# Gated cross-attention layers, ternary feed-forward and a routed mixture of experts

A Trainium2 kernel in raw Bass, and a series of changes to it. Each change is traced through the code, then its result is given.

The kernel runs 128 attention units (64 per layer). PE computes `scores` six steps ahead of `turn`, DVE takes the masked maximum in `mask_max`, ACT does `exp`, the pool normalises, and PE transposes the probabilities and multiplies them with the values in `mix`. Projections, norms, the feed-forward and the router are jobs that `PLAN` and `AFTER` insert into PE's steps; `PLACE` gives each a PSUM bank and a count on that bank's `job_free` semaphore. Scores, transposes, mixes and jobs use separate PSUM banks, some of which change hands between phases. Every engine runs its own instruction stream, and counting semaphores such as `scored`, `maxed`, `copied0`, `mixed` and `job_done` order them.

## The inputs

The reference program's inputs, by name, type and shape:

~~~text
x: float32 [2, 256, 128]
ctx_1024: float32 [2, 512, 128]
mask_1x1xSxS2_bk0: bool [1, 1, 256, 512]
mask_BxSxS2_bk1: bool [2, 256, 512]
g_xattn: float32 [2]
g_ffn: float32 [2]
L0_xattn_Wq: float32 [128, 128]
L0_xattn_bq: float32 [128]
L0_xattn_Wk: float32 [128, 128]
L0_xattn_bk: float32 [128]
L0_xattn_Wv: float32 [128, 128]
L0_xattn_bv: float32 [128]
L0_xattn_Wo: float32 [128, 128]
L0_xattn_bo: float32 [128]
L0_ffn_weight: float32 [128, 128]
L1_xattn_W_Q: float32 [1024, 128]
L1_xattn_b_Q: float32 [1024]
L1_xattn_W_K: float32 [1024, 128]
L1_xattn_b_K: float32 [1024]
L1_xattn_W_V: float32 [1024, 128]
L1_xattn_b_V: float32 [1024]
L1_xattn_W_out: float32 [128, 1024]
L1_xattn_b_out: float32 [128]
L1_ffn_Wg: float32 [128, 32]
L1_ffn_W1: float32 [32, 128, 64]
L1_ffn_W2: float32 [32, 64, 128]
L1_ffn_W3: float32 [32, 128, 64]
L1_ffn_Ws1: float32 [128, 128]
L1_ffn_Ws2: float32 [128, 128]
L1_ffn_Ws3: float32 [128, 128]
~~~

## The kernel

This version passes the check below. Parts that the changes do not touch are left out, as marked.

~~~python
import concourse.bass as bass
from concourse import mybir
from contextlib import ExitStack
F32 = mybir.dt.float32
F32R = mybir.dt.float32r
BF16 = mybir.dt.bfloat16
U8 = mybir.dt.uint8
ALU = mybir.AluOpType
ACT = mybir.ActivationFunctionType
X = mybir.AxisListType.X
P = 128
B, SQ, SK = 2, 256, 512
TOK = B * SQ
NT = TOK // P
NC = B * SK // P
NQ = SQ // P
NK = SK // P
LN_EPS = 1e-5
COL, NCOLS = {}, 0
for _name, _n in (("bq0", 1), ("bk0", 1), ("bq00", 1), ("bk00", 1), ("bq1", 8), ("bk1", 8), ("gates", 4), ("lo_k", 1), ("lo_q", 1),
                  ("neg_half", 4), ("bv0", 1), ("bv1", 8)):
    COL[_name], NCOLS = slice(NCOLS, NCOLS + _n), NCOLS + _n
FAR = 1.7e38
EXPERTS, HID, TOP = 32, 64, 4
CAP = 4 * TOK * TOP // EXPERTS
PAIRS = EXPERTS // 2
HALVES = PAIRS + 1
LEAD = 6
NS, NP, NCOL = 3, 6, 8
NV = 4
NV1 = 3
NKQ = 3
class Block:
    def __init__(self, m, layer, b, g, first):
        self.m, self.layer, self.b, self.g, self.first = m, layer, b, g, first
        self.heads, self.width, self.depth = ((4, 32, 8), (2, 64, 64))[layer]
        self.groups = (4, 8)[layer]
        self.units = self.heads * NQ
        self.end = first + self.units
        last = layer == 1 and b == B - 1 and g == self.groups - 1
        self.mix_at = self.end + (1 if last else (2, 3)[layer])
        late = layer == 1 and b == B - 1 and g >= self.groups - 2
        self.copy_at = self.mix_at + (2 if layer == 1 and not late else 1)
        self.out_at = self.copy_at + (0 if last else 1)
def make_blocks():
    blocks, first = [], 0
    for layer in range(2):
        for b in range(B):
            for g in range((4, 8)[layer]):
                blocks.append(Block(len(blocks), layer, b, g, first))
                first = blocks[-1].end
    return blocks
BLOCKS = make_blocks()
TOTAL = BLOCKS[-1].end
EXPERTS_AT = TOTAL - 1
QUADS = PAIRS // 2
STEPS = QUADS + 1
LN01_AT = 6
L1_AT = BLOCKS[8].first
Y_DONE = {(k.layer, k.b): k.out_at + 1 for k in BLOCKS if k.g == k.groups - 1}
LATE_JOBS = {"ln": 7, "logits": 8, "rank": 14, "turn_gate": 15}
LATE_ROUTER = {3: (0, 1), 5: (3,), 9: (6,), 10: (8, 9, 10), 13: (12,)}
HIDDEN_AT = {e: (e,) for e in range(2 * STEPS)}
HIDDEN_AT.update({STEPS: (), STEPS + 1: (STEPS,), STEPS + 2: (STEPS + 1,), STEPS + 3: (STEPS + 2, STEPS + 3)})
def make_plan():
    before = [("k", 0), ("kn", 0), ("ln", 0, 0), ("q", 0), ("qn", 0)]
    plan = {1: [("v0", 0)]}
    for k in BLOCKS[8:]:
        early = 1 if k.m == 10 else 0
        plan.setdefault(k.first - early - (13 if k.g or k.b else 15), []).append(("k", k.m))
        plan.setdefault(k.first - early - (11 if k.g or k.b else 12), []).append(("q", k.m))
    for n, name in enumerate(("kn", "qn", "v0")):
        plan.setdefault(LN01_AT + 7 + n, []).append((name, 1))
    for two in range(8):
        for half in range(2):
            plan.setdefault(BLOCKS[8 + 2 * two].first - 4 + 4 * half, []).append(("v1", two, half))
    plan.setdefault(18, []).append(("turn_fw",))
    plan.setdefault(LN01_AT + 5, []).append(("ln", 0, 1))
    for k in (BLOCKS[3], BLOCKS[7]):
        plan.setdefault(k.out_at, []).append(("out", k.b))
    for b in range(B):
        for o, job in ((1, ("turn_x", b)), (3, ("rotate", b)), (7, ("turn_xq", b)), (9, ("ffn", b)),
                       (14, ("ln", 2, b))):
            plan.setdefault(Y_DONE[0, b] + o, []).append(job)
    after = {}
    for o, name in ((4, "ln"), (6, "logits"), (12, "rank"), (14, "turn_gate")):
        for b in range(B):
            job = (name, 3, b) if name == "ln" else (name, b)
            if b:
                after.setdefault(LATE_JOBS[name], []).append(job)
            else:
                plan.setdefault(Y_DONE[1, b] + o, []).append(job)
    order = before + [j for t in sorted(plan) for j in plan[t]] + [j for o in sorted(after) for j in after[o]]
    number = {j: n for n, j in enumerate(order)}
    last = [j for o in after for j in after[o]]
    place, count = {}, [0, 0, 0]
    for j in order:
        i = 2 if j == ("logits", 1) else 1 if j in last else number[j] % 2
        place[j] = (i, count[i])
        count[i] += 1
    highs, count = {}, 0
    for j in order:
        if j[0] in ("k", "q", "kn", "qn"):
            count += 1
            highs[j] = count
    after = {o: tuple(js) for o, js in after.items()}
    return before, plan, after, number, place, highs
BEFORE, PLAN, AFTER, NUMBER, PLACE, HIGHS = make_plan()
MORE_ON_ACT = (36, 46, 48, 68, 70, 78, 80, 102, 110, 112)
GATE_SLOTS = 4
RING = 3
LAG = 3
WEIGHTS_AT = dict(zip((88, 90, 92, 94, 96, 98, 106, 107, 109, 110, 112, 113, 115, 116, 118, 119, 122, 123, 124, 125, 126, 127), range(22)))
WEIGHTS_LATER = {0: (22,), 1: (23, 24), 2: (25, 26)}
def on_act(u):
    return u % 2 == 1 or u in MORE_ON_ACT
SPLIT_AT = dict(zip((22, 32, 42, 49, 54, 58, 62, 66, 70, 74, 77, 80),
                    [("ctx", 0), ("ctx", 1)] + [("w1", g) for g in range(8)] + [("ctx", 2), ("ctx", 3)]))
EXPERT_PIECES = (slice(0, 6), slice(6, 12), slice(12, HALVES))
PIECES_FROM = 14
VALUES_AT = {4: (0, (0, 1, 2, 3)), 20: (1, (0,)), 22: (1, (1,)), 29: (1, (2,)), 37: (1, (3,))}
def mixes(k):
    return k.b + 1 if k.layer == 0 else k.m - 5
def turns_of_stack0(m):
    return m // 4 + (1 if m % 4 else 0)
def turns_of_stack(m):
    return (m - 8) // NKQ + 1
def turn_home(u):
    return u % 3 if u < L1_AT else u % 2
def copies_before(i, u):
    return (u - i + 2) // 3
def unit(u):
    k = [k for k in BLOCKS if k.first <= u < k.end][0]
    return (k, *divmod(u - k.first, NQ))
def build(nc, a, out):
    ctx = ExitStack()
    with ctx:
        def sb(name, shape, dt=F32):
            return ctx.enter_context(nc.sbuf_tensor(name, shape, dt))
        def sem(name):
            return ctx.enter_context(nc.semaphore(name))
        bank = [ctx.enter_context(nc.psum_tensor(f"bank{i}", [P, 512], F32)) for i in range(8)]
        score_bank = bank[0:2]
        turn_bank = bank[2:4]
        mix_bank, y_bank = bank[4], bank[7]
        turn_bank0 = [bank[2], bank[3], bank[7]]
        job_banks = bank[5:8]
        u_bank, v_bank, moe_bank = (bank[0], bank[2]), (bank[1], bank[3], bank[5]), (bank[4], bank[7])
        ident = sb("ident", [P, P])
        had = sb("had", [P, P])
        cols = sb("cols", [P, NCOLS])
        lo_k, lo_q = cols[:, COL["lo_k"]], cols[:, COL["lo_q"]]
        gates = cols[:, COL["gates"]]
        bq00, bk00 = cols[:, COL["bq00"]], cols[:, COL["bk00"]]
        bq0, bk0, bv0, bq1, bk1, bv1 = (cols[:, COL[n]] for n in ("bq0", "bk0", "bv0", "bq1", "bk1", "bv1"))
        neg_half = cols[:, COL["neg_half"]]
        tanh_g = sb("tanh_g", [P, 4])
        warm = sb("warm", [P, 1])
        x_sb = sb("x_sb", [P, NT, P])
# ... lines 160 to 167 left out
        tmp = sb("tmp", [P, NQ, P])
        masked = sb("masked", [P, NS, SK])
        probs = sb("probs", [P, NP, SK])
        neg_max = sb("neg_max", [P, NCOL])
# ... lines 172 to 231 left out
        def w1_part(n, g):
            return (w1_early if g < 4 else w1_late)[:, g % 4, n, :, :]
        def w1_values(n, g):
            return (w1_early if g < 4 else w1_late)[:, g % 4:g % 4 + 2, n, 2, :]
# ... lines 236 to 247 left out
        def expert_step(low, which, d):
            if d < QUADS:
                return homes[3 * d + which][:, 256 * low:256 * low + 256]
            c = 256 * (which % 2) + 128 * low
            return homes[3 * d + which // 2][:, c:c + 128]
        def expert_part(low, which, p):
            d, i = divmod(p, 2)
            return expert_step(low, which, d)[:, i * P:(i + 1) * P]
# ... lines 256 to 268 left out
        scored = sem("scored")
        maxed = sem("maxed")
        exped = sem("exped")
        recipped = sem("recipped")
        normed = sem("normed")
        turned = sem("turned")
        copied = [sem("copied0"), sem("copied1")]
        copied0 = [sem(f"copied0_{i}") for i in range(3)]
        mixed = sem("mixed")
        mix_copied = sem("mix_copied")
        projected_out = sem("projected_out")
        job_done = sem("job_done")
        job_free = [sem("job_free0"), sem("job_free1"), sem("logits_free")]
        half_done = sem("half_done")
        high_ready = sem("high_ready")
        split_step = sem("split_step")
        ctx_split = sem("ctx_split")
        k_staged = [sem("k_staged0"), sem("k_staged1")]
        q_staged = [sem("q_staged0"), sem("q_staged1")]
        stacked0 = [sem(f"stacked0_{i}") for i in range(4)]
        val_ready = sem("val_ready")
        w1_split = sem("w1_split")
        x1_high_ready = sem("x1_high_ready")
        k_stacked = [sem(f"k_stacked{i}") for i in range(NKQ)]
        q_stacked = [sem(f"q_stacked{i}") for i in range(NKQ)]
# ... lines 294 to 316 left out
        BY_DVE, BY_POOL = ((0, 0), (3, 1)), ((0, 1), (2, 0), (2, 1), (3, 0))
        LN = {(0, 0): 0, (0, 1): 1, (1, 0): 2, (2, 0): 3, (1, 1): 4, (2, 1): 5, (3, 0): 6, (3, 1): 7}
        def ln_tiles(n, b):
            return range(NQ * b, NQ * b + NQ)
        def normed_rows(n, b):
            return (xn_ready, NQ * (BY_DVE.index((n, b)) + 1)) if (n, b) in BY_DVE else (xn_by_pool, NQ * (BY_POOL.index((n, b)) + 1))
        def gated(e):
            return e + 1 - (e + 1) // STEPS
        def jobs_done(groups):
            return 1 + max(n for j, n in NUMBER.items() if (j[0] in ("k", "q") and j[1] - 16 in groups)
                           or (j[0] == "v1" and 2 * j[1] - 8 in groups))
        def freed(job):
            return job_free[PLACE[job][0]], PLACE[job][1] + 1
        staged_k = nc.dram_tensor("staged_k", (B, P, 4, SK), F32R, kind="Internal").ap()
        staged_gate = nc.dram_tensor("staged_gate", (B, PAIRS, 2, SQ), F32, kind="Internal").ap()
        staged_q = nc.dram_tensor("staged_q", (B, P, 4, SQ), F32R, kind="Internal").ap()
        block = ctx.enter_context(nc.Block())
        @block.sync
        def _(sp):
# ... lines 336 to 345 left out
            def stage_k0(b):
                sp.wait_ge(*freed(("kn", b)))
                for low, src in ((0, k1_high[:, b, :]), (1, k1_low[:, b, :])):
                    sp.dma_start(staged_k[b, :, low::2, :].bitcast(F32),
                                 src.bitcast(F32).unsqueeze(1).to_broadcast([P, 2, SK])).then_inc(k_staged[b], 16)
            def stage_q0(b):
                sp.wait_ge(*freed(("qn", b)))
                for low in range(2):
                    sp.dma_start(staged_q[b, :, 2 * low:2 * low + 2, :].bitcast(F32),
                                 q1_split[:, b, low, :].bitcast(F32).unsqueeze(1).to_broadcast([P, 2, SQ])).then_inc(q_staged[b], 16)
# ... lines 356 to 388 left out
            def stack_k(k):
                i, s = k.m % 2, k.m % NKQ
                sp.wait_ge(*freed(("k", k.m)))
                sp.wait_ge(scored, BLOCKS[k.m - NKQ].end)
                for h in range(2):
                    sp.dma_start(k1_both[own[h], s, h, :].bitcast(F32), k1_low[own[h], i, :].bitcast(F32)).then_inc(k_stacked[s], 16)
                    sp.dma_start(k1_both[own[1 - h], s, h, :].bitcast(F32), k1_high[own[h], s, :].bitcast(F32)).then_inc(k_stacked[s], 16)
            def stack_q(k):
                i, s = k.m % 2, k.m % NKQ
                sp.wait_ge(*freed(("q", k.m)))
                sp.wait_ge(scored, BLOCKS[k.m - NKQ].end)
                for h in range(2):
# ... lines 401 to 424 left out
            def store(b):
                sp.wait_ge(y_used, 3 + b)
                sp.dma_start(out.rearrange("b (t p) d -> p b t d", p=P)[:, b, :, :],
                             x_sb[:, NQ * b:NQ * b + NQ, :]).then_inc(stored, 16)
            sp.wait_ge(job_done, jobs_done(range(8)))
            for b in range(B):
                sp.wait_ge(*freed(("turn_gate", b)))
                sp.dma_start(staged_gate[b].rearrange("p h t -> (p h) t"), gateT[b]).then_inc(gate_staged, 16)
                sp.wait_ge(gate_staged, 16 * (b + 1))
# ... lines 434 to 439 left out
        def _(pool):
            late = [0]
            def publish_late(ins):
                late[0] += 1
                ins.then_inc(late_ready, 1)
                pool.wait_ge(late_ready, late[0])
            def rstd_of(n, b):
                pool.wait_ge(var_ready, LN[n, b] + 1)
# ... lines 448 to 455 left out
            def norm(u):
                pool.wait_ge(recipped, u + 1)
                p = probs[:, u % NP, :]
                pool.tensor_scalar(p, p, rsum[:, u % NCOL:u % NCOL + 1], 1.0, ALU.mult, ALU.mult).then_inc(normed, 1)
            splits = [0]
            def split(high, low, full, ready):
                splits[0] += 1
                pool.tensor_scalar(high, full, 1.0, 1.0, ALU.mult, ALU.mult).then_inc(split_step, 1)
                pool.wait_ge(split_step, splits[0])
                pool.tensor_tensor(low, full, high.bitcast(F32), ALU.subtract).then_inc(ready, 1)
# ... lines 466 to 510 left out
            def values(b, g):
                if b:
                    pool.wait_ge(mixed, g + 1)
                pool.wait_ge(*freed(("v0", b)))
                cols_of = [x[:, :, :].rearrange("p k (h j c) -> p k h j c", h=4, j=4)[:, :, :, g, :] for x in (val[:, g, :, :], v_flat)]
                pool.tensor_scalar(cols_of[0], cols_of[1], 1.0, 1.0, ALU.mult, ALU.mult).then_inc(val_ready, 1)
            def scale_bias(layer):
                pool.wait_ge(tanh_ready, 1)
                pool.wait_ge(*((ld["bo1"], 32) if layer else (ld["bo0"], 16)))
                bo = (bo0, bo1)[layer]
                pool.tensor_scalar(bo[:, :], bo[:, :], tanh_g[:, layer:layer + 1], 1.0, ALU.mult, ALU.mult).then_inc(bias_scaled, 1)
# ... lines 522 to 573 left out
        def _(act):
# ... lines 575 to 577 left out
            def exp(u):
                act.wait_ge(maxed, u + 1)
                if u >= NP:
                    act.wait_ge(turned, u - NP + 1)
# ... lines 582 to 586 left out
            def copy_turned(u):
                k, h, qt = unit(u)
                act.wait_ge(turned, u + 1)
                if k.m >= 2:
                    act.wait_ge(mixed, k.m - 1)
                i = turn_home(u)
                act.activation(probsT[:, k.m % 2, h, :, qt * P:qt * P + P],
                               (turn_bank if k.layer else turn_bank0)[i][:, :].rearrange("p (k q) -> p k q", q=P),
                               ACT.Copy).then_inc((copied if k.layer else copied0)[i], 1)
            def mix_copy(k):
                n = mixes(k)
                act.wait_ge(mixed, k.m + 1)
                if n in (3, 4):
                    act.wait_ge(job_done, NUMBER["out", n - 3] + 1)
# ... lines 601 to 604 left out
            def job(j):
                name, n = j[0], NUMBER[j]
                if name in ("v0", "v1", "ffn", "rank", "rotate", "out"):
                    return
                job_bank, free = job_banks[PLACE[j][0]], job_free[PLACE[j][0]]
                act.wait_ge(job_done, n + 1)
                if name in ("k", "q"):
                    k = BLOCKS[j[1]]
                    cols = SK if name == "k" else SQ
                    i, row = k.m % 2, slice(k.g, k.g + 1)
                    if k.layer == 0:
                        high, sign, bias = ((high_q, lo_q, minus_bq0), (high_k, lo_k, minus_bk0))[name == "k"]
                        act.wait_ge(minus_ready, 2)
                        act.activation(high, job_bank[:, 0:cols], ACT.Identity, bias=bias[:, 0:1],
                                       scale=sign[:, 0:1]).then_inc(high_ready, 1)
                        return
                    bias = (bq1, bk1)[name == "k"]
                    if name == "k":
                        act.wait_ge(scored, BLOCKS[k.m - NKQ].end)
                        high = k1_high[:, k.m % NKQ, :]
                    else:
                        if k.m < 10:
                            act.wait_ge(q_staged[k.m - 8], 32)
                        else:
                            act.wait_ge(q_stacked[(k.m - 2) % NKQ], 64 * turns_of_stack(k.m - 2))
                        high = q1_split[:, i, 0, :]
                    act.activation(high, job_bank[:, 0:cols], ACT.Identity, bias=bias[:, row]).then_inc(high_ready, 1)
                elif name == "kn":
                    act.activation(k1_high[:, j[1], :], job_bank[:, :], ACT.Identity, bias=bk0[:, 0:1]).then_inc(high_ready, 1)
                elif name == "qn":
                    act.activation(q1_split[:, j[1], 0, :], job_bank[:, 0:SQ], ACT.Identity, bias=bq0[:, 0:1]).then_inc(high_ready, 1)
                elif name == "ln":
                    ts = ln_tiles(*j[1:])
                    c = slice(ts[0] * P, (ts[-1] + 1) * P)
                    if j[1] == 2:
                        act.activation(x1_high[:, c], job_bank[:, 0:SQ], ACT.Copy).then_inc(x1_high_ready, 1)
                    elif j[1] == 3:
                        act.activation(xnT[:, 0, c], job_bank[:, 0:SQ], ACT.Copy).then_inc(half_done, 1)
                        act.activation(x1_high[:, c], job_bank[:, 0:SQ], ACT.Copy).then_inc(x1_high_ready, 1)
                    else:
                        act.activation(xnT[:, j[1] % 3, c], job_bank[:, 0:SQ], ACT.Copy).then_inc(free, 1)
                elif name == "turn_x":
                    act.activation(xnT[:, 1, j[1] * SQ:(j[1] + 1) * SQ], job_bank[:, 0:SQ], ACT.Copy).then_inc(free, 1)
                elif name == "turn_fw":
                    act.activation(fwT[:, :], job_bank[:, 0:P], ACT.Copy).then_inc(free, 1)
                elif name == "turn_xq":
                    act.activation(xqT[:, :], job_bank[:, 0:SQ], ACT.Copy).then_inc(free, 1)
                elif name == "logits":
                    act.wait_ge(lmax_ready, j[1] + 1)
                    for t in range(NQ):
                        ins = act.activation(ex[:, t, :], job_bank[:, t * EXPERTS:(t + 1) * EXPERTS], ACT.Exp,
                                             bias=lg[:, t:t + 1], accum_out=ls[:, t:t + 1])
                        ins.then_inc(*((free, 1) if t == NQ - 1 else (half_done, 1)))
                elif name == "turn_gate":
                    act.activation(gateT[j[1]], job_bank[0:EXPERTS, 0:SQ], ACT.Copy).then_inc(free, 1)
# ... lines 660 to 716 left out
        def _(dve):
            steps = [0]
            def step(ins):
                steps[0] += 1
                ins.then_inc(dve_step, 1)
                dve.wait_ge(dve_step, steps[0])
# ... lines 723 to 738 left out
            def add_y(layer, b, gate):
                x = x_sb[:, NQ * b:NQ * b + NQ, :]
                y = (job_banks[PLACE["out", b][0]][:, 0:SQ] if layer == 0 else moe_bank[0][:, 0:SQ] if layer == 2
                     else y_bank[:, b * SQ:b * SQ + SQ]).rearrange("p (t c) -> p t c", c=P)
                used, n = freed(("out", b)) if layer == 0 else (y_used, 2 * layer + b - 1)
                if layer < 2:
                    dve.wait_ge(biased, (1, 2, 3, 4)[2 * layer + b])
                dve.scalar_tensor_tensor(out=x, in0=y, scalar=tanh_g[:, gate:gate + 1], in1=x,
                                         op0=ALU.mult, op1=ALU.add).then_inc(used, 1)
                dve.wait_ge(used, n)
            def mask_max(u):
                k, h, qt = unit(u)
                dve.wait_ge(scored, u + 1)
                if u >= NS:
                    dve.wait_ge(exped, u - NS + 1)
                mask = mask0[:, qt, :] if k.layer == 0 else mask1[:, k.b, qt, :]
                c = u % NCOL
                dve.tensor_tensor_reduce(out=masked[:, u % NS, :], in0=score_bank[u % 2][:, :], in1=mask,
                                         scale=-float(k.depth) ** -0.5, scalar=3.0e38, op0=ALU.add, op1=ALU.min,
                                         accum_out=neg_max[:, c:c + 1]).then_inc(maxed, 1)
            def recip(u):
                c = u % NCOL
                dve.wait_ge(exped, u + 1)
                if u >= NCOL:
                    dve.wait_ge(normed, u - NCOL + 1)
                dve.reciprocal(rsum[:, c:c + 1], sums[:, c:c + 1]).then_inc(recipped, 1)
            def copy_turned(u):
                k, h, qt = unit(u)
                dve.wait_ge(turned, u + 1)
                if k.m >= 2:
                    dve.wait_ge(mixed, k.m - 1)
                i = turn_home(u)
                dve.tensor_copy(probsT[:, k.m % 2, h, :, qt * P:qt * P + P],
                                (turn_bank if k.layer else turn_bank0)[i][:, :]
                                .rearrange("p (k q) -> p k q", q=P)).then_inc((copied if k.layer else copied0)[i], 1)
            def job(j):
                name, n = j[0], NUMBER[j]
                job_bank, free = job_banks[PLACE[j][0]], job_free[PLACE[j][0]]
                if name == "v0":
                    dve.wait_ge(job_done, n + 1)
                    if j[1]:
                        dve.wait_ge(val_ready, 4)
                    dve.tensor_copy(v_flat, job_bank[:, :].rearrange("p (k c) -> p k c", k=NK)).then_inc(free, 1)
                elif name in ("kn", "qn"):
                    dve.wait_ge(high_ready, HIGHS[j])
                    if name == "kn":
                        low, bank_in, bias, high = k1_low[:, j[1], :], job_bank[:, :], bk0, k1_high[:, j[1], :]
                    else:
                        low, bank_in, bias, high = q1_split[:, j[1], 1, :], job_bank[:, 0:SQ], bq0, q1_split[:, j[1], 0, :]
                    dve.scalar_tensor_tensor(out=low, in0=bank_in, scalar=bias[:, 0:1], in1=high.bitcast(F32),
                                             op0=ALU.add, op1=ALU.subtract).then_inc(free, 1)
                elif name == "v1":
                    two, half = j[1:]
                    dve.wait_ge(job_done, n + 1)
                    if two >= 1:
                        dve.wait_ge(mixed, 8 if two < NV1 else 8 + 2 * (two - NV1 + 1))
                    dve.tensor_copy(val1[:, two % NV1, 2 * half:2 * half + 2, :],
                                    job_bank[:, :].rearrange("p (k c) -> p k c", k=2)).then_inc(free, 1)
                elif name == "ln" and j[1] >= 2:
                    dve.wait_ge(x1_high_ready, 2 * (j[1] - 2) + j[2] + 1)
                    c = slice(j[2] * SQ, (j[2] + 1) * SQ)
                    dve.tensor_tensor(x1_low[:, c], job_bank[:, 0:SQ], x1_high[:, c].bitcast(F32), ALU.subtract).then_inc(free, 1)
                elif name in ("k", "q"):
                    k = BLOCKS[j[1]]
                    i, row = k.m % 2, slice(k.g, k.g + 1)
                    if k.layer == 0:
                        dve.wait_ge(high_ready, HIGHS[j])
                        if name == "k":
                            dve.scalar_tensor_tensor(out=k0[:, 0, :], in0=job_bank[:, :], scalar=bk00[:, 0:1], in1=high_k.bitcast(F32),
                                                     op0=ALU.add, op1=ALU.add).then_inc(free, 1)
                            return
                        for h in range(2):
                            query0(h)
                        return
                    dve.wait_ge(high_ready, HIGHS[j])
                    if name == "k":
                        if k.m < 10:
                            dve.wait_ge(k_staged[k.m - 8], 32)
                        else:
                            dve.wait_ge(k_stacked[(k.m - 2) % NKQ], 64 * turns_of_stack(k.m - 2))
                        low, bank_in, bias, high = k1_low[:, i, :], job_bank[:, :], bk1, k1_high[:, k.m % NKQ, :]
                    else:
                        if k.m < 10:
                            dve.wait_ge(q_staged[k.m - 8], 32)
                        else:
                            dve.wait_ge(q_stacked[(k.m - 2) % NKQ], 64 * turns_of_stack(k.m - 2))
                        low, bank_in, bias, high = q1_split[:, i, 1, :], job_bank[:, 0:SQ], bq1, q1_split[:, i, 0, :]
                    dve.scalar_tensor_tensor(out=low, in0=bank_in, scalar=bias[:, row], in1=high.bitcast(F32),
                                             op0=ALU.add, op1=ALU.subtract).then_inc(free, 1)
            def query0(h):
                i, r = PLACE["q", 0][0], slice(32 * h, 32 * h + 32)
                ins = dve.scalar_tensor_tensor(out=q0[r, 0, h, :], in0=job_banks[i][r, 0:SQ], scalar=bq00[r, 0:1],
                                               in1=high_q[r, :].bitcast(F32), op0=ALU.add, op1=ALU.add)
                ins.then_inc(q0_ready if h < 3 else job_free[i], 1)
            def quantise(b, part):
                j = ("rotate", b)
# ... lines 835 to 849 left out
                else:
                    steps_of([dve.tensor_scalar(tmp[:, t, :], raw[:, t, :], qs[:, 2, t:t + 1], rounder, ALU.mult, ALU.add)
                              for t in range(NQ)])
                    dve.tensor_scalar(tmp[:, :, :], tmp[:, :, :], rounder + 7.0, -rounder, ALU.min, ALU.add).then_inc(job_free[i], 1)
                    dve.wait_ge(*freed(j))
                    for t in range(NQ):
                        dve.tensor_scalar(xq[:, t, :], tmp[:, t, :], -8.0, qs[:, 1, t:t + 1], ALU.max, ALU.mult).then_inc(xq_ready, 1)
            def ternary(part):
                if part == 0:
# ... lines 859 to 869 left out
            def feed_forward(b, o):
# ... lines 871 to 878 left out
                if o == 10:
# ... lines 880 to 884 left out
                    dve.scalar_tensor_tensor(out=x, in0=job_bank[:, 0:SQ].rearrange("p (t c) -> p t c", c=P),
                                             scalar=tanh_g[:, 2:3], in1=x, op0=ALU.mult, op1=ALU.add).then_inc(free, 1)
                    dve.wait_ge(*freed(("ffn", b)))
                    ln_stats(2, b)
            def router(b, o):
# ... lines 890 to 896 left out
                if o == 7 - b:
                    dve.wait_ge(job_done, NUMBER["logits", b] + 1)
                    job_bank = job_banks[PLACE["logits", b][0]]
                    logits = job_bank[:, 0:NQ * EXPERTS].rearrange("p (t e) -> p t e", e=EXPERTS)
                    dve.tensor_reduce(lg[:, :], logits, X, ALU.max, negate=True).then_inc(lmax_ready, 1)
                if o == 8:
                    dve.wait_ge(late_ready, 9)
                    dve.wait_ge(*freed(("logits", b)))
                    step(dve.reciprocal(lr[:, :], ls[:, :]))
                    step(dve.tensor_tensor(sc[:, :, :], ex[:, :, :], lr[:, :].unsqueeze(2).to_broadcast([P, NQ, EXPERTS]), ALU.mult))
# ... lines 907 to 920 left out
                if o == (12 if b else 13):
# ... lines 922 to 926 left out
                    dve.scalar_tensor_tensor(out=kept[:, :, :], in0=rank, scalar=float(CAP), in1=sel[:, :, :],
                                             op0=ALU.is_lt, op1=ALU.mult).then_inc(free, 1)
                    dve.wait_ge(*freed(("rank", b)))
                    dve.tensor_tensor(wgt[:, :, :], kept[:, :, :], sc[:, :, :], ALU.mult).then_inc(wgt_ready, 1)
            dve.wait_ge(ld["x0"], 16)
            ln_stats(0, 0)
            dve.wait_ge(ld["cols"], 16)
            for dst, bias, sign in ((minus_bk0, bk00, lo_k), (minus_bq0, bq00, lo_q)):
                dve.tensor_scalar(dst[:, :], bias[:, :], sign[:, 0:1], None, ALU.mult).then_inc(minus_ready, 1)
            ln_norm(0, 0)
            dve.wait_ge(late_ready, 2)
# ... lines 938 to 1012 left out
        def _(pe):
            def turn_tiles(dst, tiles, rows=P):
                for t, src in enumerate(tiles):
                    ins = pe.transpose(dst[0:rows, t * P:t * P + P], src, ident[:, :])
                return ins
            def three(dst, high, low, moving_high, moving_low):
                pe.matmul(dst, high, moving_high, start=True, stop=False)
                pe.matmul(dst, high, moving_low, start=False, stop=False)
                return pe.matmul(dst, low, moving_high, start=False, stop=True)
            def job(j):
                name, (i, before) = j[0], PLACE[j]
                job_bank = job_banks[i]
                if before:
                    pe.wait_ge(job_free[i], before)
                if name in ("k", "q"):
                    k = BLOCKS[j[1]]
                    if k.layer == 1:
                        pe.wait_ge(w1_split, k.g + 1)
                        high, low = (w1_part(n, k.g)[:, 0 if name == "q" else 1, :] for n in range(2))
                        if name == "q":
                            pe.wait_ge(*freed(("ln", 2, k.b)))
                            c = slice(k.b * SQ, k.b * SQ + SQ)
                            ins = three(job_bank[:, 0:SQ], high, low, x1_high[:, c], x1_low[:, c])
                        else:
                            pe.wait_ge(ctx_split, 2 * k.b + 2)
                            c = slice(k.b * SK, k.b * SK + SK)
                            ins = three(job_bank[:, :], high, low, ctx_high[:, c], ctx_low[:, c])
# ... lines 1040 to 1042 left out
                    if name == "q":
                        pe.wait_ge(*freed(("ln", 0, 0)))
                        ins = pe.matmul(job_bank[:, 0:SQ], w00T[:, 0, :], xnT[:, 0, 0:SQ], start=True, stop=True)
                    else:
                        pe.wait_ge(ld["ctx0"], 16)
                        ins = pe.matmul(job_bank[:, :], w00T[:, 1, :], ctxT[:, 0:SK], start=True, stop=True)
                elif name == "kn":
                    pe.wait_ge(ld["w0"], 16)
                    pe.wait_ge(ld[f"ctx{j[1]}"], 16)
                    ins = pe.matmul(job_bank[:, :], w0T[:, 1, :], ctxT[:, j[1] * SK:j[1] * SK + SK], start=True, stop=True)
                elif name == "qn":
                    pe.wait_ge(*freed(("ln", 0, j[1])))
                    ins = pe.matmul(job_bank[:, 0:SQ], w0T[:, 0, :], xnT[:, 0, j[1] * SQ:j[1] * SQ + SQ], start=True, stop=True)
                elif name == "v0":
# ... lines 1057 to 1077 left out
                elif name == "turn_x":
                    pe.wait_ge(*freed(("out", j[1])))
                    ins = turn_tiles(job_bank, [x_sb[:, t, :] for t in ln_tiles(1, j[1])])
                elif name == "rotate":
                    pe.wait_ge(ld["had"], 16)
                    pe.wait_ge(*freed(("turn_x", j[1])))
                    b = j[1]
                    for t in range(NQ):
# ... lines 1086 to 1093 left out
                elif name == "ffn":
                    pe.wait_ge(*freed(("turn_fw",)))
                    pe.wait_ge(*freed(("turn_xq", j[1])))
                    for t in range(NQ):
                        ins = pe.matmul(job_bank[:, t * P:t * P + P], xqT[:, t * P:t * P + P], fwT[:, :], start=True, stop=True)
                elif name == "logits":
                    pe.wait_ge(ld["wg"], 16)
                    pe.wait_ge(half_done, 2 * j[1] + 1)
# ... lines 1102 to 1109 left out
                    for i in range(NQ):
                        t = j[1] * NQ + i
                        for s in range(t + 1):
                            ins = pe.matmul(job_bank[:, i * EXPERTS:(i + 1) * EXPERTS],
                                            (before_b if s == t else ones_b)[:, :], sel_b[:, s, :],
                                            start=(s == 0), stop=(s == t))
                else:
                    pe.wait_ge(wgt_ready, j[1] + 1)
                    ins = turn_tiles(job_bank, [wgt[:, t, :] for t in range(NQ)], rows=EXPERTS)
                ins.then_inc(job_done, 1)
            def scores(u):
                k, h, qt = unit(u)
                dst = score_bank[u % 2][:, :]
                i, q = k.m % 2, slice(qt * P, qt * P + P)
                if u >= 2:
                    pe.wait_ge(maxed, u - 1)
                if k.layer == 0:
                    if k.m == 0:
                        pe.wait_ge(*freed(("k", 0)))
                        if h < 3:
                            pe.wait_ge(q0_ready, h + 1)
                        else:
                            pe.wait_ge(*freed(("q", 0)))
                    else:
                        pe.wait_ge(stacked0[k.m % 4], 80 * turns_of_stack0(k.m))
                    pe.matmul(dst, q0[:, k.m % 4, h, q], k0[:, k.m % 4, :], start=True, stop=True).then_inc(scored, 1)
                else:
                    pe.wait_ge(late_ready, 6)
                    s = k.m % NKQ
                    pe.wait_ge(k_stacked[s], 64 * turns_of_stack(k.m))
                    pe.wait_ge(q_stacked[s], 64 * turns_of_stack(k.m))
                    pe.matmul(dst, q1_high[:, s, h, q], k1_high[:, s, :], start=True, stop=False)
                    pe.matmul(dst, q1_both[:, s, h, q], k1_both[:, s, h, :], start=False, stop=True).then_inc(scored, 1)
            def turn(u):
                pe.wait_ge(normed, u + 1)
                i = turn_home(u)
                if u < L1_AT:
                    if u >= 3:
                        pe.wait_ge(copied0[i], u // 3)
                elif u < L1_AT + 2:
                    pe.wait_ge(copied0[i], copies_before(i, L1_AT))
                else:
                    pe.wait_ge(copied[i], (u - L1_AT) // 2)
                turn_tiles((turn_bank0 if u < L1_AT else turn_bank)[i], [probs[:, u % NP, n * P:n * P + P] for n in range(NK)]).then_inc(turned, 1)
            def mix(k):
                if k.layer:
                    for i in range(2):
                        pe.wait_ge(copied[i], (k.end - L1_AT) // 2)
                else:
                    for i in range(3):
                        pe.wait_ge(copied0[i], copies_before(i, k.end))
                if k.layer == 0:
                    pe.wait_ge(val_ready, k.m + 1)
                    v = val[:, k.g, :, :]
                    first, last = k.g == 0, k.g == k.groups - 1
                else:
                    two, odd = divmod(k.m - 8, 2)
                    for half in range(2):
                        pe.wait_ge(*freed(("v1", two, half)))
                    v = val1[:, two % NV1, :, odd * P:odd * P + P]
                    first = last = True
                if first and k.m:
                    pe.wait_ge(mix_copied, mixes(k) - 1)
                w = k.width
                for i in range(NK):
                    for h in range(k.heads):
                        ins = pe.matmul(mix_bank[w * h:w * h + w, 0:SQ], v[:, i, w * h:w * h + w],
                                        probsT[:, k.m % 2, h, i, :], start=(first and i == 0), stop=(last and i == NK - 1))
                ins.then_inc(mixed, 1)
            def project_out(k):
                n = mixes(k)
                pe.wait_ge(mix_copied, n)
                if k.g == 0:
                    pe.wait_ge(ld["bo1"], 32)
                    if k.b:
                        pe.wait_ge(y_used, 1)
                    else:
                        pe.wait_ge(copied0[2], copies_before(2, L1_AT))
                for t in range(NQ):
                    c = k.b * SQ + t * P
                    ins = pe.matmul(y_bank[:, c:c + P], mixT[:, n % 2, t * P:t * P + P],
                                    w1_out[:, k.g, :], start=(k.g == 0 and t == 0),
                                    stop=(k.g == k.groups - 1), skip_group_check=True)
                ins.then_inc(projected_out, 1)
            def keep_busy(n):
                for _ in range(n):
                    pe.matmul(mix_bank[:, 0:SQ], val[:, 0, 0, :], val[:, 0, 0:2, :], start=True, stop=True)
            pe.wait_ge(late_ready, 1)
            keep_busy(4)
            for j in BEFORE:
                if j[0] == "ln":
                    pe.wait_ge(ld["ident"], 16)
                job(j)
                keep_busy({"kn": 1, "ln": 1, "qn": 2}.get(j[0], 0))
            def attend(t):
                if 0 <= t + LEAD < TOTAL:
                    scores(t + LEAD)
                for j in PLAN.get(t, ()):
                    job(j)
                for k in BLOCKS:
                    if t == k.mix_at:
                        mix(k)
                    if t == k.out_at and k.layer:
                        project_out(k)
                if 0 <= t < TOTAL:
                    turn(t)
            for t in range(-LEAD, EXPERTS_AT):
                attend(t)
                if t < -1:
                    keep_busy(1)
            def up(e, which, out, ready):
                b, d = divmod(e, STEPS)
                c = slice(b * SQ, b * SQ + SQ)
                if b == 0:
                    pe.wait_ge(weights_split, 3 * d + which + 1)
                if which == 0 and e >= 2:
                    pe.wait_ge(silu_ready, e - 1)
                if which == 1 and e >= 3:
                    pe.wait_ge(hid_ready, e - 2)
                for i, p in enumerate(range(2 * d, min(2 * d + 2, HALVES))):
# ... lines 1230 to 1232 left out
            def down(e):
                b, d = divmod(e, STEPS)
                if e == 0:
                    pe.wait_ge(mix_copied, mixes(BLOCKS[-1]))
                if d == 0 and b:
                    pe.wait_ge(*freed(("logits", 1)))
                if b == 0:
                    pe.wait_ge(weights_split, 3 * d + 3)
# ... lines 1241 to 1255 left out
            for b in range(B):
                for p in range(HALVES):
# ... lines 1258 to 1260 left out
                    if n == 0:
                        pe.wait_ge(maxed, TOTAL)
                        pe.wait_ge(*freed(("ln", 3, 0)))
                    if n == 2:
                        pe.wait_ge(copied[0], (TOTAL - L1_AT) // 2)
                    if n == 3:
                        pe.wait_ge(copied[1], (TOTAL - L1_AT) // 2)
                    if p % 2 == 0:
                        up(e, 0, u_bank, u_ready)
# ... lines 1270 to 1275 left out
                    for j in AFTER.get(n, ()):
                        if j == ("ln", 3, 1):
                            pe.wait_ge(*freed(("logits", 0)))
                        job(j)
            for e in range(2 * STEPS - LAG, 2 * STEPS):
# ... lines 1281 to 1332 left out
def kernel(**inputs):
# ... lines 1334 to 1339 left out
    def give(name, array):
        arrays[f"in_{name}"] = array
        args[name] = nc.dram_tensor(f"in_{name}", array.shape, _mybir.dt.from_np(array.dtype), kind="ExternalInput").ap()
    for name, array in lay_out(inputs, _np).items():
        give(name, _np.ascontiguousarray(array))
    out = nc.dram_tensor("out_0", (2, 256, 128), _mybir.dt.float32, kind="ExternalOutput").ap()
# ... lines 1346 to 1349 left out
~~~

## The check

Each version is built for the chip and then run in the instruction-level simulator with its race detector on. The run must end, and the outputs must be finite and agree with the reference within bounds. A version can fail by a data race (a PSUM bank conflict among them), a semaphore race, a deadlock, NaN or inf, wrong values, a read of memory that it has not written, or a refusal by the build. The simulator fills memory that was never written with NaN and refuses most reads of bytes that still belong to an earlier tile.

## Change 1, to the kernel above

~~~diff
--- before.py
+++ after.py
@@ -40,7 +40,7 @@
         last = layer == 1 and b == B - 1 and g == self.groups - 1
         self.mix_at = self.end + (1 if last else (2, 3)[layer])
         late = layer == 1 and b == B - 1 and g >= self.groups - 2
-        self.copy_at = self.mix_at + (2 if layer == 1 and not late else 1)
+        self.copy_at = self.mix_at + (2 if layer == 0 or not late else 1)
         self.out_at = self.copy_at + (0 if last else 1)
 def make_blocks():
     blocks, first = [], 0
@@ -1151,7 +1151,7 @@
                 else:
                     pe.wait_ge(copied[i], (u - L1_AT) // 2)
                 turn_tiles((turn_bank0 if u < L1_AT else turn_bank)[i], [probs[:, u % NP, n * P:n * P + P] for n in range(NK)]).then_inc(turned, 1)
-            def mix(k):
+            def mix(k, parts):
                 if k.layer:
                     for i in range(2):
                         pe.wait_ge(copied[i], (k.end - L1_AT) // 2)
@@ -1171,11 +1171,12 @@
                 if first and k.m:
                     pe.wait_ge(mix_copied, mixes(k) - 1)
                 w = k.width
-                for i in range(NK):
+                for i in parts:
                     for h in range(k.heads):
                         ins = pe.matmul(mix_bank[w * h:w * h + w, 0:SQ], v[:, i, w * h:w * h + w],
                                         probsT[:, k.m % 2, h, i, :], start=(first and i == 0), stop=(last and i == NK - 1))
-                ins.then_inc(mixed, 1)
+                if NK - 1 in parts:
+                    ins.then_inc(mixed, 1)
             def project_out(k):
                 n = mixes(k)
                 pe.wait_ge(mix_copied, n)
@@ -1207,8 +1208,12 @@
                 for j in PLAN.get(t, ()):
                     job(j)
                 for k in BLOCKS:
-                    if t == k.mix_at:
-                        mix(k)
+                    if k.layer == 0:
+                        for half in range(2):
+                            if t == k.mix_at + half:
+                                mix(k, (2 * half, 2 * half + 1))
+                    elif t == k.mix_at:
+                        mix(k, range(NK))
                     if t == k.out_at and k.layer:
                         project_out(k)
                 if 0 <= t < TOTAL:
~~~

The change issues each layer 0 `mix` as two halves in consecutive steps of `attend` and moves that layer's `copy_at` one step later. Two things are to be checked: whether the partial sums in `mix_bank` stay intact between the halves, with one increment of `mixed` per block, and whether `PLAN` puts each job behind those it waits for, `("q", 8)` behind `("ln", 2, 0)` included.

Layer 0 block m has its halves at steps 8m + 10 and 8m + 11, and the next block starts at 8m + 18. Between them PE writes the score, turn and job banks, while `mix_bank` is `bank[4]`. `start` needs `i == 0`, so the second half accumulates. Of the two halves, `NK - 1 in parts` holds only for (2, 3), so `mixed` rises once per block.

For block 3, `copy_at` goes from 35 to 36, `out_at` to 37 and `Y_DONE[0, 0]` to 38. `("ln", 2, 0)`, 14 steps later, moves from 51 to 52. `("q", 8)` stands at 64 - 12 = 52, and the `BLOCKS[8:]` loop appends it first. `PLAN[52]` thus holds `("q", 8)`, number 17, then `("ln", 2, 0)`, number 18, place (0, 9).

In `("q", 8)` PE stops at `pe.wait_ge(*freed(("ln", 2, k.b)))`: `job_free[0]` at 10. Even numbers 0 to 16 give nine. The tenth is DVE's `x1_low` subtraction, behind `x1_high_ready`, which ACT raises after `job_done` reaches 19. That increment is `("ln", 2, 0)`'s, behind PE's own wait, so the circle closes.

Verdict: it deadlocks.

Result: the version deadlocked.

~~~text
DeadlockException: Deadlock detected!
simulate(): machine quiescent with 23 timeline(s) still parked — deadlock:
  core 0 I-1350: parked on SemWait { wait: SyncWait { sync_type: semaphore, id: 146, ant_name: Some("job_done"), wait_mode: sem_ge_imm, wait_value: Some(18), wait_reg: None }, receive_overhead_ns: 4 }
  core 0 I-144: parked on SemWait { wait: SyncWait { sync_type: semaphore, id: 148, ant_name: Some("job_free1"), wait_mode: sem_ge_imm, wait_value: Some(9), wait_reg: None }, receive_overhead_ns: 0 }
  core 0 I-2550: parked on SemWait { wait: SyncWait { sync_type: semaphore, id: 151, ant_name: Some("high_ready"), wait_mode: sem_ge_imm, wait_value: Some(8), wait_reg: None }, receive_overhead_ns: 11 }
[cut]
~~~

## Change 2, to the kernel above

~~~diff
--- before.py
+++ after.py
@@ -62,6 +62,8 @@
 LATE_ROUTER = {3: (0, 1), 5: (3,), 9: (6,), 10: (8, 9, 10), 13: (12,)}
 HIDDEN_AT = {e: (e,) for e in range(2 * STEPS)}
 HIDDEN_AT.update({STEPS: (), STEPS + 1: (STEPS,), STEPS + 2: (STEPS + 1,), STEPS + 3: (STEPS + 2, STEPS + 3)})
+JOB_BANKS = 4
+TWO_BANKS_AT = 60
 def make_plan():
     before = [("k", 0), ("kn", 0), ("ln", 0, 0), ("q", 0), ("qn", 0)]
     plan = {1: [("v0", 0)]}
@@ -74,7 +76,7 @@
     for two in range(8):
         for half in range(2):
             plan.setdefault(BLOCKS[8 + 2 * two].first - 4 + 4 * half, []).append(("v1", two, half))
-    plan.setdefault(18, []).append(("turn_fw",))
+    plan.setdefault(21, []).append(("turn_fw",))
     plan.setdefault(LN01_AT + 5, []).append(("ln", 0, 1))
     for k in (BLOCKS[3], BLOCKS[7]):
         plan.setdefault(k.out_at, []).append(("out", k.b))
@@ -93,9 +95,13 @@
     order = before + [j for t in sorted(plan) for j in plan[t]] + [j for o in sorted(after) for j in after[o]]
     number = {j: n for n, j in enumerate(order)}
     last = [j for o in after for j in after[o]]
-    place, count = {}, [0, 0, 0]
+    one_bank = [j for t in plan if t < TWO_BANKS_AT for j in plan[t]]
+    place, count = {}, [0] * JOB_BANKS
     for j in order:
-        i = 2 if j == ("logits", 1) else 1 if j in last else number[j] % 2
+        if j in before or j == ("logits", 1):
+            i = {"k": 0, "kn": 1, "ln": 2, "logits": 2, "q": 3, "qn": 0}[j[0]]
+        else:
+            i = 1 if j in last else 0 if j in one_bank else number[j] % 2
         place[j] = (i, count[i])
         count[i] += 1
     highs, count = {}, 0
@@ -106,6 +112,7 @@
     after = {o: tuple(js) for o, js in after.items()}
     return before, plan, after, number, place, highs
 BEFORE, PLAN, AFTER, NUMBER, PLACE, HIGHS = make_plan()
+SECOND_BANK = next(j for j in PLACE if PLACE[j] == (1, 1))
 MORE_ON_ACT = (36, 46, 48, 68, 70, 78, 80, 102, 110, 112)
 GATE_SLOTS = 4
 RING = 3
@@ -127,6 +134,10 @@
     return (m - 8) // NKQ + 1
 def turn_home(u):
     return u % 3 if u < L1_AT else u % 2
+def score_home(u):
+    return u % 3 if u < L1_AT else (u + 1) % 2
+def maxed_before(u):
+    return max((v + 1 for v in range(u) if score_home(v) == score_home(u)), default=0)
 def copies_before(i, u):
     return (u - i + 2) // 3
 def unit(u):
@@ -140,11 +151,11 @@
         def sem(name):
             return ctx.enter_context(nc.semaphore(name))
         bank = [ctx.enter_context(nc.psum_tensor(f"bank{i}", [P, 512], F32)) for i in range(8)]
-        score_bank = bank[0:2]
+        score_bank = [bank[0], bank[1], bank[6]]
         turn_bank = bank[2:4]
         mix_bank, y_bank = bank[4], bank[7]
         turn_bank0 = [bank[2], bank[3], bank[7]]
-        job_banks = bank[5:8]
+        job_banks = [bank[5], bank[6], bank[7], bank[3]]
         u_bank, v_bank, moe_bank = (bank[0], bank[2]), (bank[1], bank[3], bank[5]), (bank[4], bank[7])
         ident = sb("ident", [P, P])
         had = sb("had", [P, P])
@@ -278,7 +289,7 @@
         mix_copied = sem("mix_copied")
         projected_out = sem("projected_out")
         job_done = sem("job_done")
-        job_free = [sem("job_free0"), sem("job_free1"), sem("logits_free")]
+        job_free = [sem("job_free0"), sem("job_free1"), sem("logits_free"), sem("first_q_free")]
         half_done = sem("half_done")
         high_ready = sem("high_ready")
         split_step = sem("split_step")
@@ -753,7 +764,7 @@
                     dve.wait_ge(exped, u - NS + 1)
                 mask = mask0[:, qt, :] if k.layer == 0 else mask1[:, k.b, qt, :]
                 c = u % NCOL
-                dve.tensor_tensor_reduce(out=masked[:, u % NS, :], in0=score_bank[u % 2][:, :], in1=mask,
+                dve.tensor_tensor_reduce(out=masked[:, u % NS, :], in0=score_bank[score_home(u)][:, :], in1=mask,
                                          scale=-float(k.depth) ** -0.5, scalar=3.0e38, op0=ALU.add, op1=ALU.min,
                                          accum_out=neg_max[:, c:c + 1]).then_inc(maxed, 1)
             def recip(u):
@@ -1024,6 +1035,8 @@
                 job_bank = job_banks[i]
                 if before:
                     pe.wait_ge(job_free[i], before)
+                if j == SECOND_BANK:
+                    pe.wait_ge(maxed, L1_AT - 1)
                 if name in ("k", "q"):
                     k = BLOCKS[j[1]]
                     if k.layer == 1:
@@ -1119,10 +1132,12 @@
                 ins.then_inc(job_done, 1)
             def scores(u):
                 k, h, qt = unit(u)
-                dst = score_bank[u % 2][:, :]
+                dst = score_bank[score_home(u)][:, :]
                 i, q = k.m % 2, slice(qt * P, qt * P + P)
-                if u >= 2:
-                    pe.wait_ge(maxed, u - 1)
+                if maxed_before(u):
+                    pe.wait_ge(maxed, maxed_before(u))
+                elif score_home(u) == 2:
+                    pe.wait_ge(*freed(("kn", 0)))
                 if k.layer == 0:
                     if k.m == 0:
                         pe.wait_ge(*freed(("k", 0)))
~~~

The change rotates layer 0 scores through three banks, adds a fourth job bank, and places most jobs before step 60 in one bank. Two things are to be checked: whether `bank[6]` passes from `("kn", 0)` to the scores and on to `SECOND_BANK` with every read finished, and whether each job in `bank[5]` can be released through `job_free[0]` without needing a later job.

`("kn", 0)` sits at place (1, 0), in `bank[6]`. ACT reads it, then DVE, behind `high_ready`, reads it and raises `job_free[1]` to 1. Unit 2 is the first score there; `maxed_before(2)` is 0, so PE waits on `freed(("kn", 0))`, that same count. Each later unit there waits for `maxed` at u - 2, the read of unit u - 3. The last is unit 62. `SECOND_BANK` is `("v1", 0, 0)`, in step 60; its wait for 63 covers that read, and `scores(62)` was issued in step 56.

`bank[5]` takes `("k", 0)`, `("qn", 0)`, all planned jobs up to `("k", 10)` in step 58, then `("q", 10)`, each raising `job_free[0]` once. Their further waits point backwards. `("v0", 1)` needs `val_ready` at 4, from `("v0", 0)`; `("q", 8)` follows `("ln", 2, 0)`. `("k", 8)`, `("k", 9)` and `("k", 10)` need `scored` at 48, 56 and 64, issued in steps 41, 49 and 57, ahead of their steps 49, 55 and 58. `k_stacked[2]`, for `("k", 10)`, needs `("k", 8)`. No release needs a later job.

Verdict: it passes the check.

Result: the version passed the check.

## Change 3, on top of change 2

~~~diff
--- before.py
+++ after.py
@@ -69,14 +69,14 @@
     plan = {1: [("v0", 0)]}
     for k in BLOCKS[8:]:
         early = 1 if k.m == 10 else 0
-        plan.setdefault(k.first - early - (13 if k.g or k.b else 15), []).append(("k", k.m))
-        plan.setdefault(k.first - early - (11 if k.g or k.b else 12), []).append(("q", k.m))
+        plan.setdefault(k.first - early - (14 if k.m == 9 else 13 if k.g or k.b else 15), []).append(("k", k.m))
+        plan.setdefault(k.first - early - (12 if k.m < 10 else 11), []).append(("q", k.m))
     for n, name in enumerate(("kn", "qn", "v0")):
-        plan.setdefault(LN01_AT + 7 + n, []).append((name, 1))
+        plan.setdefault(LN01_AT + 7 + 2 * n, []).append((name, 1))
     for two in range(8):
         for half in range(2):
             plan.setdefault(BLOCKS[8 + 2 * two].first - 4 + 4 * half, []).append(("v1", two, half))
-    plan.setdefault(21, []).append(("turn_fw",))
+    plan.setdefault(18, []).append(("turn_fw",))
     plan.setdefault(LN01_AT + 5, []).append(("ln", 0, 1))
     for k in (BLOCKS[3], BLOCKS[7]):
         plan.setdefault(k.out_at, []).append(("out", k.b))
@@ -95,13 +95,9 @@
     order = before + [j for t in sorted(plan) for j in plan[t]] + [j for o in sorted(after) for j in after[o]]
     number = {j: n for n, j in enumerate(order)}
     last = [j for o in after for j in after[o]]
-    one_bank = [j for t in plan if t < TWO_BANKS_AT for j in plan[t]]
-    place, count = {}, [0] * JOB_BANKS
+    place, count = {}, [0, 0, 0]
     for j in order:
-        if j in before or j == ("logits", 1):
-            i = {"k": 0, "kn": 1, "ln": 2, "logits": 2, "q": 3, "qn": 0}[j[0]]
-        else:
-            i = 1 if j in last else 0 if j in one_bank else number[j] % 2
+        i = 2 if j == ("logits", 1) else 1 if j in last else number[j] % 2
         place[j] = (i, count[i])
         count[i] += 1
     highs, count = {}, 0
@@ -764,7 +760,7 @@
                     dve.wait_ge(exped, u - NS + 1)
                 mask = mask0[:, qt, :] if k.layer == 0 else mask1[:, k.b, qt, :]
                 c = u % NCOL
-                dve.tensor_tensor_reduce(out=masked[:, u % NS, :], in0=score_bank[score_home(u)][:, :], in1=mask,
+                dve.tensor_tensor_reduce(out=masked[:, u % NS, :], in0=score_bank[u % 2][:, :], in1=mask,
                                          scale=-float(k.depth) ** -0.5, scalar=3.0e38, op0=ALU.add, op1=ALU.min,
                                          accum_out=neg_max[:, c:c + 1]).then_inc(maxed, 1)
             def recip(u):
~~~

The change moves several jobs in `PLAN`, returns `PLACE` to two alternating banks plus one for `("logits", 1)`, and makes `mask_max` index `score_bank` by `u % 2`. Two things are to be checked: whether `mask_max(u)` reads the bank that `scores(u)` wrote, and whether `pe` reaches the job named by `SECOND_BANK` only after issuing the scores that its wait on `maxed` counts.

`scores(u)` writes `score_bank[score_home(u)]`, u % 3 below unit 64, while `mask_max(u)` now reads `score_bank[u % 2]`. For unit 2 these are `bank[6]` and `bank[0]`, so DVE would read a bank that unit 2's scores are not in. That fault needs scores to be issued first.

`PLACE` again alternates by `number[j] % 2`. Number 1, `("kn", 0)`, gets (1, 0), and number 3, `("q", 0)`, gets (1, 1). `SECOND_BANK`, the first job with place (1, 1), is therefore `("q", 0)`, the fourth entry of `BEFORE`. PE runs `for j in BEFORE:` to its end before the loop over `attend`, which calls `scores`.

In `job(("q", 0))` PE reaches `pe.wait_ge(maxed, L1_AT - 1)`, a wait for 63, with `maxed` at 0. `maxed` is raised by `mask_max(u)`, which waits for `scored` at u + 1; `scored` is raised by the matmuls in `scores`. Those stand behind PE's own wait, so the circle is closed. ACT waits for `job_done` at 4 and DVE for `high_ready` at 3, both for the same job. PE stops before any `mask_max` can read a bank, so the first fault is never met.

Verdict: it deadlocks.

Result: the version deadlocked.

~~~text
DeadlockException: Deadlock detected!
simulate(): machine quiescent with 19 timeline(s) still parked — deadlock:
  core 0 I-1034: parked on SemWait { wait: SyncWait { sync_type: semaphore, id: 146, ant_name: Some("job_done"), wait_mode: sem_ge_imm, wait_value: Some(4), wait_reg: None }, receive_overhead_ns: 4 }
  core 0 I-2081: parked on SemWait { wait: SyncWait { sync_type: semaphore, id: 152, ant_name: Some("high_ready"), wait_mode: sem_ge_imm, wait_value: Some(3), wait_reg: None }, receive_overhead_ns: 7 }
  core 0 I-2082: parked on DeviceAcquire { device: Engine { engine: DVE, component: WAIT_STAGE }, role: OTHER, parts: DeviceParts { mask: 65535, mode: 0 } }
  core 0 I-2084: parked on DeviceAcquire { device: Engine { engine: DVE, component: WAIT_STAGE }, role: OTHER, parts: DeviceParts { mask: 65535, mode: 0 } }
[cut]
~~~

## Change 4, on top of change 2

~~~diff
--- before.py
+++ after.py
@@ -69,10 +69,10 @@
     plan = {1: [("v0", 0)]}
     for k in BLOCKS[8:]:
         early = 1 if k.m == 10 else 0
-        plan.setdefault(k.first - early - (13 if k.g or k.b else 15), []).append(("k", k.m))
-        plan.setdefault(k.first - early - (11 if k.g or k.b else 12), []).append(("q", k.m))
+        plan.setdefault(k.first - early - (14 if k.m == 9 else 13 if k.g or k.b else 15), []).append(("k", k.m))
+        plan.setdefault(k.first - early - (12 if k.m < 10 else 11), []).append(("q", k.m))
     for n, name in enumerate(("kn", "qn", "v0")):
-        plan.setdefault(LN01_AT + 7 + n, []).append((name, 1))
+        plan.setdefault(LN01_AT + 7 + 2 * n, []).append((name, 1))
     for two in range(8):
         for half in range(2):
             plan.setdefault(BLOCKS[8 + 2 * two].first - 4 + 4 * half, []).append(("v1", two, half))
@@ -1035,8 +1035,6 @@
                 job_bank = job_banks[i]
                 if before:
                     pe.wait_ge(job_free[i], before)
-                if j == SECOND_BANK:
-                    pe.wait_ge(maxed, L1_AT - 1)
                 if name in ("k", "q"):
                     k = BLOCKS[j[1]]
                     if k.layer == 1:
@@ -1132,12 +1130,10 @@
                 ins.then_inc(job_done, 1)
             def scores(u):
                 k, h, qt = unit(u)
-                dst = score_bank[score_home(u)][:, :]
+                dst = score_bank[u % 2][:, :]
                 i, q = k.m % 2, slice(qt * P, qt * P + P)
-                if maxed_before(u):
-                    pe.wait_ge(maxed, maxed_before(u))
-                elif score_home(u) == 2:
-                    pe.wait_ge(*freed(("kn", 0)))
+                if u >= 2:
+                    pe.wait_ge(maxed, u - 1)
                 if k.layer == 0:
                     if k.m == 0:
                         pe.wait_ge(*freed(("k", 0)))
~~~

The change moves several early jobs in `PLAN`, makes `scores` write `score_bank[u % 2]` under a wait for `maxed` at `u - 1`, and drops the wait at `SECOND_BANK`. Two things are to be checked: whether jobs that write `bank[6]` are ordered against every `mask_max` read of it, and whether `mask_max(u)`, indexing by `score_home(u)`, reads the bank that `scores(u)` wrote.

`("kn", 0)` writes `bank[6]` before any scores. `mask_max` reads that bank for u % 3 == 2 below unit 64, the last being unit 62. PE's next job there is `("v1", 0, 0)` in step 60, after `scores(66)` in the same step, whose wait for `maxed` at 65 already covers unit 62. Dropping the wait at `SECOND_BANK` leaves this place ordered; the moved jobs keep their order and places.

`scores(u)` now writes `score_bank[u % 2]`, while `mask_max(u)` reads `score_bank[score_home(u)]`, index u % 3. Units 0 and 1 agree. `mask_max(2)` reads `bank[6]`, which holds the product of `("kn", 0)`; that gives wrong values but no conflict, and would show only when outputs are compared.

`mask_max(3)` reads `bank[0]`. `scores(4)` writes `bank[0]` after `maxed` reaches u - 1 = 3, which counts units 0 to 2. Unit 3's read raises `maxed` to 4, so PE may write `bank[0]` while DVE is still reading it. The Trainium skill's PSUM page calls this a bank collision that corrupts the read. It comes during the run, before any comparison.

Verdict: it fails with a data race.

Result: the version failed with a data race.

~~~text
PsumBankConflict: PSUM bank conflict (core 0): PE WRITE(bank0) and the earlier DVE READ(bank0) both use PSUM bank 0, partitions 0-31, and nothing orders them: the earlier instruction is DVE instruction #31 and engine PE is only synchronized with DVE instructions through #29. Two engines may not access one 2048-byte PSUM bank within the same 32-partition quadrant at the same time, reads included and whether or not their bytes overlap (here partitions 0-127 on DVE and 0-127 on PE): the bank is one single-ported RAM per partition and the hardware does not arbitrate. On trn2 the NEFF runs to completion and NRT reports TRAINIUM_NC_ERROR_TYPE_PSUM_COLLISION (NRT_EXEC_COMPLETED_WITH_ERR, code 1004), a colliding read can return corrupted data and a colliding Activation or DVE write is mostly dropped; measured for every pairing of a PE write, an Activation read or write and a DVE read or write in one block, clean across quadrants and across banks. Order the two with a semaphore wait, or put them on different banks. (neuron-cc's scheduler fences such pairs, in a pass concourse does not run; Tile serializes the accesses to each PSUM bank.)
[cut]
~~~
